# Moving the PSUM evacuations of the setup phase (bias columns, adjacency transpose, bias rows, bias term) from the Vector engine to the Scalar engine, with the setup handshake reordered on three engines

A Trainium2 kernel in raw Bass, reviewed for correctness before it was run.

## The reference

~~~python
import numpy as np
import jax
import jax.numpy as jnp
def _softmax(x, axis=-1):
    return jax.nn.softmax(x, axis=axis)
def _gelu(x):
    return jax.nn.gelu(x, approximate=True)
def _silu(x):
    return jax.nn.silu(x)
def _sigmoid(x):
    return jax.nn.sigmoid(x)
def _layernorm(x, axis=-1, eps=1e-05):
    m = jnp.mean(x, axis=axis, keepdims=True)
    v = jnp.var(x, axis=axis, keepdims=True)
    return (x - m) / jnp.sqrt(v + eps)
def _scatter_add(tgt, idx, src, axis=0):
    return tgt.at[idx].add(src)
def _segment_sum(src, seg, n):
    return jax.ops.segment_sum(src, seg, n)
kernel_name = 'mk_adj_preln_d2_adj_r2_8e2663'
def setup_inputs(seed: int=0):
    np.random.seed(seed)
    _w = jnp.asarray
    def _rec_inputs():
        import jax
        import jax.numpy as jnp
        _gk = jax.random.key(seed)
        x = -0.0003929 + 0.9999 * jax.random.normal(jax.random.fold_in(_gk, 1), (128, 128, 128), jnp.float32)
        _a = jax.random.bernoulli(jax.random.fold_in(_gk, 2), 0.03125, (128, 128))
        _a = jnp.logical_or(_a, jnp.swapaxes(_a, -1, -2))
        _a = jnp.logical_or(_a, jnp.eye(128, dtype=bool))
        _af = _a.astype(jnp.float32)
        _d = jnp.maximum(_af.sum(-1), 1.0) ** (-0.5)
        _af = _af * _d[..., :, None] * _d[..., None, :]
        adj = _af
        return (x, adj)
    x, adj = _rec_inputs()
    def _L0_gnn_setup():
        import jax, jax.numpy as jnp
        import numpy as np
        B, N, D_IN, HID, D_OUT = (64, 512, 128, 128, 128)
        key = jax.random.key(seed)
        kf, ka, kw1, kw2 = jax.random.split(key, 4)
        features = jax.random.normal(kf, (B, N, D_IN), dtype=jnp.float32)
        A = jax.random.uniform(ka, (N, N), dtype=jnp.float32)
        A = 0.5 * (A + A.T)
        lim1 = float(np.sqrt(6.0 / (D_IN + HID)))
        lim2 = float(np.sqrt(6.0 / (HID + D_OUT)))
        W1 = jax.random.uniform(kw1, (D_IN, HID), minval=-lim1, maxval=lim1, dtype=jnp.float32)
        b1 = jnp.zeros((HID,), jnp.float32)
        W2 = jax.random.uniform(kw2, (HID, D_OUT), minval=-lim2, maxval=lim2, dtype=jnp.float32)
        b2 = jnp.zeros((D_OUT,), jnp.float32)
        return {'features': features, 'A': A, 'W1': W1, 'b1': b1, 'W2': W2, 'b2': b2}
    _L0_gnn_all = _L0_gnn_setup()
    _L0_gnn_in = {k: v for k, v in _L0_gnn_all.items() if k in ('W1', 'b1', 'W2', 'b2')}
    del _L0_gnn_all
    def _L1_gnn_setup():
        import jax, jax.numpy as jnp
        import numpy as np
        B, T, D, H = (64, 1024, 128, 128)
        MAX_SKIP = 4
        def _lstm_last(Wih, Whh, bih, bhh, xs):
            N, _, Hd = xs.shape
            bias = bih + bhh
            def step(carry, x_t):
                h, c = carry
                g = x_t @ Wih.T + h @ Whh.T + bias
                i, f, gg, o = jnp.split(g, 4, axis=-1)
                c = jax.nn.sigmoid(f) * c + jax.nn.sigmoid(i) * jnp.tanh(gg)
                h = jax.nn.sigmoid(o) * jnp.tanh(c)
                return ((h, c), None)
            init = (jnp.zeros((N, Hd), xs.dtype), jnp.zeros((N, Hd), xs.dtype))
            (h_last, _), _ = jax.lax.scan(step, init, jnp.swapaxes(xs, 0, 1))
            return h_last
        key = jax.random.key(seed)
        ks = jax.random.split(key, 8)
        s = 0.05
        x = jax.random.normal(ks[0], (B, T, D), jnp.float32)
        adj = jax.random.uniform(ks[1], (T, T), jnp.float32) / T
        Wg0 = jax.random.normal(ks[2], (D, H), jnp.float32) * s
        bg0 = jnp.zeros((H,), jnp.float32)
        Wg1 = jax.random.normal(ks[3], (H, H), jnp.float32) * s
        bg1 = jnp.zeros((H,), jnp.float32)
        Wih = jax.random.normal(ks[4], (MAX_SKIP, 4 * H, H), jnp.float32) * s
        Whh = jax.random.normal(ks[5], (MAX_SKIP, 4 * H, H), jnp.float32) * s
        bih = jax.random.normal(ks[6], (MAX_SKIP, 4 * H), jnp.float32) * s
        bhh = jax.random.normal(ks[7], (MAX_SKIP, 4 * H), jnp.float32) * s
        return dict(x=x, adj=adj, Wg0=Wg0, bg0=bg0, Wg1=Wg1, bg1=bg1, Wih=Wih, Whh=Whh, bih=bih, bhh=bhh)
    _L1_gnn_all = _L1_gnn_setup()
    _L1_gnn_in = {k: v for k, v in _L1_gnn_all.items() if k in ('Wg0', 'bg0', 'Wg1', 'bg1', 'Wih', 'Whh', 'bih', 'bhh')}
    del _L1_gnn_all
    return {'x': x, 'adj': adj, 'L0_gnn_W1': _L0_gnn_in['W1'], 'L0_gnn_b1': _L0_gnn_in['b1'], 'L0_gnn_W2': _L0_gnn_in['W2'], 'L0_gnn_b2': _L0_gnn_in['b2'], 'L1_gnn_Wg0': _L1_gnn_in['Wg0'], 'L1_gnn_bg0': _L1_gnn_in['bg0'], 'L1_gnn_Wg1': _L1_gnn_in['Wg1'], 'L1_gnn_bg1': _L1_gnn_in['bg1'], 'L1_gnn_Wih': _L1_gnn_in['Wih'], 'L1_gnn_Whh': _L1_gnn_in['Whh'], 'L1_gnn_bih': _L1_gnn_in['bih'], 'L1_gnn_bhh': _L1_gnn_in['bhh']}
def reference(x, adj, L0_gnn_W1, L0_gnn_b1, L0_gnn_W2, L0_gnn_b2, L1_gnn_Wg0, L1_gnn_bg0, L1_gnn_Wg1, L1_gnn_bg1, L1_gnn_Wih, L1_gnn_Whh, L1_gnn_bih, L1_gnn_bhh):
    import jax
    import jax.numpy as jnp
    def _L0_gnn_ref(features, A, W1, b1, W2, b2):
        import jax, jax.numpy as jnp
        import numpy as np
        B, N, D_IN, HID, D_OUT = (64, 512, 128, 128, 128)
        deg = jnp.sum(A, axis=0) + jnp.sum(A, axis=1) - jnp.diagonal(A)
        d_inv_sqrt = jnp.where(deg > 0, jax.lax.rsqrt(deg), 0.0)
        L = jnp.diag(deg) - A
        L_norm = d_inv_sqrt[:, None] * L * d_inv_sqrt[None, :]
        _, U = jnp.linalg.eigh(L_norm)
        agg = jnp.einsum('mn,bnd->bmd', U.T, features)
        h = jax.nn.relu(agg @ W1 + b1)
        out = h @ W2 + b2
        return jnp.einsum('nm,bmd->bnd', U, out)
    def _L1_gnn_ref(x, adj, Wg0, bg0, Wg1, bg1, Wih, Whh, bih, bhh):
        import jax, jax.numpy as jnp
        import numpy as np
        B, T, D, H = (64, 1024, 128, 128)
        MAX_SKIP = 4
        def _lstm_last(Wih, Whh, bih, bhh, xs):
            N, _, Hd = xs.shape
            bias = bih + bhh
            def step(carry, x_t):
                h, c = carry
                g = x_t @ Wih.T + h @ Whh.T + bias
                i, f, gg, o = jnp.split(g, 4, axis=-1)
                c = jax.nn.sigmoid(f) * c + jax.nn.sigmoid(i) * jnp.tanh(gg)
                h = jax.nn.sigmoid(o) * jnp.tanh(c)
                return ((h, c), None)
            init = (jnp.zeros((N, Hd), xs.dtype), jnp.zeros((N, Hd), xs.dtype))
            (h_last, _), _ = jax.lax.scan(step, init, jnp.swapaxes(xs, 0, 1))
            return h_last
        h = jax.nn.relu(jnp.einsum('ts,bsh->bth', adj, x @ Wg0 + bg0))
        h = jax.nn.relu(jnp.einsum('ts,bsh->bth', adj, h @ Wg1 + bg1))
        Bv, Tv, Hd = h.shape
        for p in range(1, MAX_SKIP + 1):
            nw = Tv // p
            wins = h[:, :nw * p, :].reshape(Bv * nw, p, Hd)
            last = _lstm_last(Wih[p - 1], Whh[p - 1], bih[p - 1], bhh[p - 1], wins)
            idx = jnp.arange(nw) * p + (p - 1)
            h = h.at[:, idx, :].set(last.reshape(Bv, nw, Hd))
        return h
    h = jnp.maximum(_layernorm(x, axis=-1), 0.0)
    x = x + _L0_gnn_ref(h, adj, L0_gnn_W1, L0_gnn_b1, L0_gnn_W2, L0_gnn_b2)
    h = jnp.maximum(_layernorm(x, axis=-1), 0.0)
    x = x + _L1_gnn_ref(h, adj, L1_gnn_Wg0, L1_gnn_bg0, L1_gnn_Wg1, L1_gnn_bg1, L1_gnn_Wih, L1_gnn_Whh, L1_gnn_bih, L1_gnn_bhh)
    return x
_drawn_inputs = setup_inputs
def setup_inputs(seed=0):
    import zlib
    import numpy as np
    out = dict(_drawn_inputs(seed))
    spreads = {'L0_gnn_b1': (0.0, 0.1),
     'L0_gnn_b2': (0.0, 0.1),
     'L1_gnn_bg0': (0.0, 0.8),
     'L1_gnn_bg1': (0.0, 0.8)}
    factors = {'L1_gnn_Wg0': 8.0,
     'L1_gnn_Wg1': 8.0,
     'L1_gnn_Wih': 7.425,
     'L1_gnn_Whh': 8.0,
     'L1_gnn_bih': 3.173,
     'L1_gnn_bhh': 3.222}
    for name, (base, spread) in spreads.items():
        noise = np.random.default_rng([zlib.crc32(name.encode()), seed]).standard_normal(out[name].shape)
        drawn = base * np.exp(spread * noise) if base else spread * noise
        out[name] = jnp.asarray(drawn.astype(out[name].dtype))
    for name, factor in factors.items():
        out[name] = (out[name] * factor).astype(out[name].dtype)
    return out
~~~

## The kernel before

This version passed the check below.

Parts that the change does not touch are left out, as marked.

~~~python
from contextlib import ExitStack
import concourse.bass as bass
from concourse import mybir
F32 = mybir.dt.float32
F16 = mybir.dt.float16
I32 = mybir.dt.int32
ALU = mybir.AluOpType
ACT = mybir.ActivationFunctionType
AX_X = mybir.AxisListType.X
N = 128
NB = 128
CB = 4
CW = CB * N
GROUP = 4
GROUPS = NB // (CB * GROUP)
EARLY = (GROUPS - 1) * GROUP * CB
SKIPS = 4
GATES = 4
EPS = 1e-5
LOAD_PARTS = 8
STEPS = N - 2
STATS_FROM, STATS_SINGLE = 20, 42
UNROLL = 2
STARTS = (0, UNROLL, STATS_FROM, STATS_SINGLE, 64, 84, 106, STEPS)
STRETCHES = [(first, end, first, 0 if first < STATS_FROM else 2 if first < STATS_SINGLE else 1)
             for first, end in zip(STARTS[:-1], STARTS[1:])]
assert sum((end - first) * stats for first, end, _, stats in STRETCHES) == NB
SHIFTS = 12
LOCAL_PASSES = 2
HALF = N // 2
CELL_MARGIN = 0.02
PIVOT_OPS = 4
REFINEMENTS = 4
CLOSE = 2e-6
DEFLATED = 3.4e-7
BIG = 1e18
TINY = 1e-30
GATE_BLOCK = (0, 2, 1, 3)
GATE_FUNC = (ACT.Sigmoid, ACT.Tanh, ACT.Sigmoid, ACT.Sigmoid)
I_, G_, F_, O_ = range(4)
LSTM_BATCHES = {1: 4, 2: 8, 3: 8, 4: 16}
LO_SCALE = 2048.0
WEIGHT_TOP = 2.0 ** 14
EXPONENT_BITS = 0x7F800000
SPLIT_BLOCKS = 2 * (SKIPS - 1) * GATES
SPLIT = SPLIT_BLOCKS * N
# ... lines 47 to 60 left out
PLAN, UNITS = lstm_plan()
# ... lines 62 to 65 left out
def build_program(nc, x, adj, W1, b1, W2, b2, Wg0, bg0, Wg1, bg1, Wih, Whh, bih, bhh, out):
    with ExitStack() as ctx:
        def sb(name, shape):
            return ctx.enter_context(nc.sbuf_tensor(name, shape, F32))
        def sem(name):
            return ctx.enter_context(nc.semaphore(name))
        X = sb("X", [N, NB * N])
        H = sb("H", [N, NB * N])
        gate_weights = sb("gate_weights", [N, GATES * N])
        split_weights = ctx.enter_context(nc.sbuf_tensor("split_weights", [N, 3 * SPLIT], F16))
        w_hi, w_lo, w_hi_small = (split_weights[:, i * SPLIT:(i + 1) * SPLIT] for i in range(3))
        ident16 = ctx.enter_context(nc.sbuf_tensor("ident16", [N, 2 * N], F16))
# ... lines 78 to 82 left out
        U = sb("U", [N, N])
        U_T = sb("U_T", [N, N])
# ... lines 85 to 88 left out
        bias_cols = sb("bias_cols", [N, 20])
        b1_col, b2_col, bg0_col, bg1_col = (bias_cols[:, i:i + 1] for i in range(16, 20))
        b2_row, bg1_row = sb("b2_row", [N, N]), sb("bg1_row", [N, N])
        bg0_term = sb("bg0_term", [N, N])
        ln_stats = sb("ln_stats", [N, 6 * NB])
        ln_mean2, ln_var = sb("ln_mean2", [N, NB]), sb("ln_var", [N, NB])
# ... lines 95 to 119 left out
        Y, Y_T, LU, E = tile(), tile(), tile(), tile()
# ... lines 121 to 131 left out
        w_max, w_max2, w_root, w_power, w_scale, w_descale = (sign_tmp[:, i:i + 1] for i in range(52, 58))
        Xv = X[:, :].rearrange("p (b d) -> p b d", d=N)
        H16 = H[:, :].bitcast(F16)
        Hv = H16.rearrange("p (b k t) -> p b k t", k=2, t=N)
        staged_weights = H[:, 0:2 * SKIPS * GATES * N].rearrange("p (m c) -> p m c", c=N)
        used_blocks = [m for m in range(2 * SKIPS * GATES) if not SKIPS * GATES <= m < SKIPS * GATES + GATES]
        N_BLOCKS = len(used_blocks)
        scaled_weights = H[:, NB * N - SPLIT:]
        squares = H[:, 2 * SKIPS * GATES * N:2 * SKIPS * GATES * N + SPLIT]
        bank = [ctx.enter_context(nc.psum_tensor(f"bank{i}", [N, 512], F32)) for i in range(8)]
        p_x, p_row, p_prod, p_q = (bank[i][:, 0:N] for i in range(4))
        v_col = small[:, 14:15]
        p_norm2, p_alpha, p_diag = bank[2][:, N:N + 1], bank[4][:, 0:1], bank[5][:, 0:1]
        small_loaded, weights_loaded, x_loaded = sem("small_loaded"), sem("weights_loaded"), sem("x_loaded")
        stored, consts = sem("stored"), sem("consts")
        degree_psum, degree_ready, degree_root = sem("degree_psum"), sem("degree_ready"), sem("degree_root")
        inv_root_ready, inv_root_row = sem("inv_root_ready"), sem("inv_root_row")
        half_lap_ready, half_lap_T = sem("half_lap_ready"), sem("half_lap_T")
        setup_pe, setup_dve = sem("setup_pe"), sem("setup_dve")
        blocks_turned, blocks_copied = sem("blocks_turned"), sem("blocks_copied")
        dve_step = sem("dve_step")
        a_ready, x_col_ready, x_diag_ready = sem("a_ready"), sem("x_col_ready"), sem("x_diag_ready")
        e_next_ready, next_row_psum, next_row_ready = sem("e_next_ready"), sem("next_row_psum"), sem("next_row_ready")
        prod_ready, norm_ready, v_ready, tv_ready = sem("prod_ready"), sem("norm_ready"), sem("v_ready"), sem("tv_ready")
        bv_ready, vq_ready, q_ready = sem("bv_ready"), sem("vq_ready"), sem("q_ready")
        ln_var_ready, ln_std_ready, ln_scales, ln1_done = sem("ln_var_ready"), sem("ln_std_ready"), sem("ln_scales"), sem("ln1_done")
        radius_ready, radius_row, diag_psum, pivot_step = sem("radius_ready"), sem("radius_row"), sem("diag_psum"), sem("pivot_step")
        alpha_psum, columns_ready = sem("alpha_psum"), sem("columns_ready")
        alpha_ready, index_sum_ready, index_ready = sem("alpha_ready"), sem("index_sum_ready"), sem("index_ready")
        tri_ready, tri_rows = sem("tri_ready"), sem("tri_rows")
        fwd_pivot, bwd_pivot, fwd_recip, bwd_recip = sem("fwd_pivot"), sem("bwd_pivot"), sem("fwd_recip"), sem("bwd_recip")
        fwd_nonzero, bwd_nonzero = sem("fwd_nonzero"), sem("bwd_nonzero")
        y_norm2, y_norm, y_ready, y_turned, y_copied = sem("y_norm2"), sem("y_norm"), sem("y_ready"), sem("y_turned"), sem("y_copied")
        qy_psum, u_ready, ut_ready = sem("qy_psum"), sem("u_ready"), sem("ut_ready")
        lu_psum, lu_ready, gram_psum, rayleigh_psum = sem("lu_psum"), sem("lu_ready"), sem("gram_psum"), sem("rayleigh_psum")
        lam_ready, lam_row, e_ready, correction_psum = sem("lam_ready"), sem("lam_row"), sem("e_ready"), sem("correction_psum")
        signed_ready, signed_turned, vectors_ready = sem("signed_ready"), sem("signed_turned"), sem("vectors_ready")
# ... lines 169 to 189 left out
        def _(sp):
            sp.dma_start(adj_s[:, :], adj).then_inc(small_loaded, 16)
            for i, a in enumerate((b1, b2, bg0, bg1)):
                sp.dma_start(bias_rows[16 + i:17 + i, :], a.rearrange("(o c) -> o c", o=1)).then_inc(weights_loaded, 16)
            sp.dma_start(bias_rows[0:16, :], bih.rearrange("p (g r) -> (p g) r", r=N)).then_inc(weights_loaded, 16)
            sp.dma_start(bias_rows2[:, :], bhh.rearrange("p (g r) -> (p g) r", r=N)).then_inc(weights_loaded, 16)
            for t, a in ((w1, W1), (w2, W2), (wg0, Wg0), (wg1, Wg1)):
                sp.dma_start(t[:, :], a).then_inc(weights_loaded, 16)
            sp.dma_start(staged_weights[:, 0:16, :], Wih.rearrange("p (g r) c -> r (p g) c", r=N)).then_inc(weights_loaded, 16)
            sp.dma_start(staged_weights[:, 16:32, :], Whh.rearrange("p (g r) c -> r (p g) c", r=N)).then_inc(weights_loaded, 16)
            part = NB // LOAD_PARTS
            for q in range(LOAD_PARTS):
# ... lines 202 to 208 left out
        WEIGHT_LOADS = 16 * 12
        @block.gpsimd
        def _(gp):
            pool = nc.gpsimd
            pool.memset(ones[:, :], 1.0).then_inc(consts, 1)
            pool.memset(tiny_col, 1e-30).then_inc(consts, 1)
            pool.memset(eps_col, EPS).then_inc(consts, 1)
            pool.memset(ident[:, :], 0.0).then_inc(consts, 1)
            pool.memset(below[:, :], 1.0).then_inc(consts, 1)
            pool.iota(shift_index[:, :], [[1, SHIFTS]], base=1, channel_multiplier=0,
# ... lines 219 to 223 left out
            gp.wait_ge(consts, 8)
            pool.affine_select(out=ident[:, 0:N], in_=ident[:, 0:N], compare_op=ALU.not_equal, fill=1.0,
                               base=0, pattern=[[-1, N]], channel_multiplier=1).then_inc(consts, 1)
            pool.affine_select(out=below[:, :], in_=below[:, :], compare_op=ALU.is_gt, fill=0.0,
                               base=0, pattern=[[-1, N]], channel_multiplier=1).then_inc(consts, 1)
            gp.wait_ge(consts, 10)
            pool.tensor_copy(ident16[:, 0:N], ident[:, 0:N]).then_inc(consts, 1)
            pool.tensor_scalar(ident16[:, N:2 * N], ident[:, 0:N], 1.0 / LO_SCALE, None, ALU.mult).then_inc(consts, 1)
            gp.wait_ge(weights_loaded, WEIGHT_LOADS)
            half, first, per = SPLIT // 2, GATES * N, SKIPS * GATES * N
            for i in range(2):
# ... lines 235 to 239 left out
            pool.tensor_tensor(w_lo, scaled_weights, w_hi, ALU.subtract).then_inc(weights_split, 1)
            pool.tensor_scalar(w_hi_small, w_hi, 1.0 / LO_SCALE, None, ALU.mult).then_inc(weights_split, 1)
            gp.wait_ge(ln1_done, NB)
            gp.wait_ge(vectors_ready, 1)
# ... lines 244 to 250 left out
        def _(act):
            A_ = nc.scalar
            act.wait_ge(degree_ready, 1)
            A_.activation(small[:, 4:5], small[:, 3:4], ACT.Sqrt).then_inc(degree_root, 1)
            act.wait_ge(consts, 10)
            A_.copy(e_next, ident[:, 1:2]).then_inc(e_next_ready, 1)
            def reflect_act(k, w):
                act.wait_ge(x_col_ready, k + 1)
                A_.activation(x_diag[:, w:N], ident[:, w:N], ACT.Copy, scale=x_col).then_inc(x_diag_ready, 1)
                A_.copy(e_pair, ident[:, bass.ds(k, 2)]).then_inc(columns_ready, 1)
                A_.copy(below_now, below[:, bass.ds(k + 1, 1)]).then_inc(columns_ready, 1)
                act.wait_ge(prod_ready, k + 1)
                A_.activation(small[:, 10:11], p_norm2, ACT.Sqrt, bias=tiny_col).then_inc(norm_ready, 1)
                act.wait_ge(next_row_psum, k + 1)
                A_.copy(next_row[:, w:N], p_row[:, w:N]).then_inc(next_row_ready, 1)
                A_.copy(e_next, ident[:, bass.ds(k + 2, 1)]).then_inc(e_next_ready, 1)
            for first, end, w, _ in STRETCHES:
                with act.Fori(first // UNROLL, end // UNROLL) as turn:
                    for i in range(UNROLL):
                        reflect_act(turn * UNROLL + i, w)
            def ln_std(b0, b1):
                A_.activation(ln_var[:, b0:b1], ln_var[:, b0:b1], ACT.Sqrt, bias=eps_col, scale=1.0 / N).then_inc(ln_std_ready, 1)
            act.wait_ge(ln_var_ready, 1)
            ln_std(0, NB)
            act.wait_ge(w_max2_ready, 1)
            A_.activation(w_root, w_max2, ACT.Sqrt).then_inc(w_root_ready, 1)
            act.wait_ge(w_scale_ready, 1)
            for m in range(N_BLOCKS // 4):
                act.wait_ge(blocks_turned, 4 * (m + 1))
                if m == 0:
                    A_.copy(gate_weights[:, :], bank[4][:, :]).then_inc(blocks_copied, 1)
                else:
                    A_.activation(scaled_weights[:, (m - 1) * 512:m * 512], bank[4 + m % 4][:, :], ACT.Copy,
                                  scale=w_scale).then_inc(blocks_copied, 1)
            act.wait_ge(blocks_copied, N_BLOCKS // 4)
            A_.copy(sign_tmp[:, 58:59], w_root).then_inc(weights_scaled, SPLIT_BLOCKS // 4)
            act.wait_ge(weights_split, 2)
            act.wait_ge(ln_scales, 2)
            with act.Fori(0, NB) as b:
                A_.activation(H[:, bass.ds(b * N, N)], X[:, bass.ds(b * N, N)], ACT.Relu,
                              bias=ln_shift[:, bass.ds(b, 1)], scale=ln_scale[:, bass.ds(b, 1)]).then_inc(ln1_done, 1)
            act.wait_ge(y_norm2, 1)
            A_.activation(small[:, 31:32], small[:, 30:31], ACT.Sqrt).then_inc(y_norm, 1)
            A_.copy(sign_tmp[:, 63:64], small[:, 30:31]).then_inc(gate_ready, GATES_AHEAD)
            A_.copy(sign_tmp[:, 62:63], small[:, 30:31]).then_inc(state_ready, STATES_AHEAD)
            A_.copy(sign_tmp[:, 61:62], small[:, 30:31]).then_inc(x1_ready, X1_AHEAD)
            act.wait_ge(vectors_ready, 1)
            def first_layer(g):
                for j in range(GROUP):
                    act.wait_ge(agg_psum, g * GROUP + (j + 1))
                    A_.copy(slot_a[j], bank[j][:, :]).then_inc(agg_ready, 1)
                for j in range(GROUP):
                    act.wait_ge(hidden_psum, g * GROUP + (j + 1))
                    A_.activation(slot_b[j], bank[4 + j][:, :], ACT.Relu, bias=b1_col).then_inc(hidden_ready, 1)
            with act.Fori(0, GROUPS - 1) as g:
                first_layer(g)
# ... lines 307 to 310 left out
            def normalise(g, j):
                for b in range(CB):
                    at = g * (GROUP * CB) + (j * CB + b)
                    last = A_.activation(ln_slot[j][:, b * N:(b + 1) * N], X[:, bass.ds(at * N, N)], ACT.Relu,
                                         bias=ln_shift[:, bass.ds(at, 1)], scale=ln_scale[:, bass.ds(at, 1)])
                last.then_inc(ln2_ready, 1)
            def second_layer(g, more):
                for j in range(GROUP):
                    act.wait_ge(g0_biased, g * GROUP + (j + 1))
                    A_.activation(slot_b[j], slot_b[j], ACT.Relu).then_inc(g0_ready, 1)
                if more:
                    for j in range(GROUP):
                        act.wait_ge(z_psum, g * GROUP + (j + 1))
                        normalise(g + 1, j)
                for j in range(GROUP):
                    act.wait_ge(mix_psum, g * GROUP + (j + 1))
                    A_.activation(H[:, bass.ds(g * (GROUP * CW) + j * CW, CW)], bank[4 + j][:, :], ACT.Relu).then_inc(state_ready, 1)
            for j in range(GROUP):
                normalise(0, j)
# ... lines 330 to 337 left out
            for p in range(1, SKIPS + 1):
                L = PLAN[p]
                with act.Fori(0, L['iters']) as it:
                    def gates(a, s):
                        u, g, _ = unit_offsets(a, s)
                        last_unit = it * L['units'] + (L['units0'] + u - 1 + H_AHEAD)
                        for n, gi in enumerate(gates_of(s)):
# ... lines 345 to 349 left out
                            c = (p - 1) * GATES + GATE_BLOCK[gi]
                            A_.activation(unit(gate_slot[a][gi], p), unit(bank[4 * a + gi], p), GATE_FUNC[gi],
                                          bias=bias_cols[:, c:c + 1],
                                          scale=1.0 if p == 1 else w_descale).then_inc(gate_ready, 1)
                    def tanh_c(a, s):
                        u, _, _ = unit_offsets(a, s)
                        act.wait_ge(c_ready, it * L['units'] + (L['units0'] + u + 1))
                        A_.activation(unit(tanh_slot(a, p), p), unit(c_slot[a], p), ACT.Tanh).then_inc(tanh_ready, 1)
                    if p == 1:
                        gates(0, 0)
# ... lines 360 to 368 left out
        def _(pe):
            T = nc.tensor
# ... lines 371 to 373 left out
            pe.wait_ge(consts, 10)
            mm(bank[0][:, 0:1], adj_s[:, :], ones[:, 0:1]).then_inc(degree_psum, 1)
            pe.wait_ge(inv_root_ready, 1)
            mm(p_row, small[:, 6:7].to_broadcast([N, N]), ident[:, 0:N]).then_inc(inv_root_row, 1)
            pe.wait_ge(half_lap_ready, 1)
            T.transpose(p_x, B, ident[:, 0:N]).then_inc(half_lap_T, 1)
            pe.wait_ge(radius_ready, 1)
            mm(bank[6][:, 0:N], small[:, 22:23].to_broadcast([N, N]), ident[:, 0:N]).then_inc(radius_row, 1)
            def reflect_pe(k, w, with_pivot):
                pe.wait_ge(e_next_ready, k + 1)
                pe.wait_ge(x_col_ready, k + 1)
                mm(p_alpha, x_col.to_broadcast([N, N]), e_next).then_inc(alpha_psum, 1)
                pe.wait_ge(a_ready, k + 1)
                mm(bank[2][:, w:N + 1], x_col.to_broadcast([N, N]), AX[:, w:N + 1]).then_inc(prod_ready, 1)
                mm(p_row[:, w:N], e_next.to_broadcast([N, N]), A[:, w:N]).then_inc(next_row_psum, 1)
                pe.wait_ge(x_diag_ready, k + 1)
                mm(p_x[:, w:N], ones[:, :], x_diag[:, w:N])
                pe.wait_ge(columns_ready, k * 2 + 1)
                if with_pivot:
                    pe.wait_ge(pivot_step, k * PIVOT_OPS)
                mm(p_diag, e_diag.to_broadcast([N, N]), A[:, bass.ds(k, 1)]).then_inc(diag_psum, 1)
                pe.wait_ge(v_ready, k + 1)
                pe.wait_ge(q_ready, k + 1)
                mm(p_q, v_col.to_broadcast([N, N]), Q_T).then_inc(vq_ready, 1)
            for first, end, w, _ in STRETCHES:
                with pe.Fori(first // UNROLL, end // UNROLL) as turn:
                    for i in range(UNROLL):
                        reflect_pe(turn * UNROLL + i, w, first > 0 or i > 0)
            pe.wait_ge(tri_ready, 2)
            mm(p_x, ones[:, :], x_diag).then_inc(tri_rows, 1)
            mm(p_row, ones[:, :], Z).then_inc(tri_rows, 1)
            pe.wait_ge(w_max_ready, 1)
            mm(p_q, w_max.to_broadcast([N, N]), ident[:, 0:N]).then_inc(w_max_row, 1)
            pe.wait_ge(setup_dve, 1)
            T.transpose(bank[4][:, 0:20], bias_rows[:, :], ident[0:20, 0:20]).then_inc(setup_pe, 1)
            T.transpose(bank[5][:, 0:N], adj_s[:, :], ident[:, 0:N]).then_inc(setup_pe, 1)
            pe.wait_ge(setup_dve, 2)
            mm(bank[6][:, 0:N], b2_col.to_broadcast([N, N]), ident[:, 0:N]).then_inc(setup_pe, 1)
            mm(bank[7][:, 0:N], bg1_col.to_broadcast([N, N]), ident[:, 0:N]).then_inc(setup_pe, 1)
            pe.wait_ge(setup_dve, 3)
            mm(bank[4][:, 0:N], ones[:, :], adj_T[:, :]).then_inc(setup_pe, 1)
            pe.wait_ge(setup_dve, 6)
            for m in range(N_BLOCKS):
                if m >= 16:
                    pe.wait_ge(blocks_copied, m // 4 - 3)
                T.transpose(bank[4 + m // 4 % 4][:, (m % 4) * N:(m % 4 + 1) * N], staged_weights[:, used_blocks[m], :],
                            ident[:, 0:N]).then_inc(blocks_turned, 1)
            pe.wait_ge(index_sum_ready, 1)
            mm(bank[2][:, 0:1], B, ones[:, 0:1]).then_inc(index_ready, 1)
            pe.wait_ge(y_ready, 1)
            T.transpose(p_x, Y_T, ident[:, 0:N]).then_inc(y_turned, 1)
            pe.wait_ge(y_copied, 1)
            mm(p_row, Q_T, Y).then_inc(qy_psum, 1)
            mm(p_prod, Y, Q_T).then_inc(qy_psum, 1)
            with pe.Fori(0, REFINEMENTS) as r:
                pe.wait_ge(u_ready, r + 1)
                pe.wait_ge(ut_ready, r + 1)
                mm(p_row, lap, U[:, :]).then_inc(lu_psum, 1)
                mm(p_x, U[:, :], U[:, :]).then_inc(gram_psum, 1)
                pe.wait_ge(lu_ready, r + 1)
                mm(p_prod, U[:, :], LU).then_inc(rayleigh_psum, 1)
                pe.wait_ge(lam_ready, r + 1)
                mm(p_q, small[:, 3:4].to_broadcast([N, N]), ident[:, 0:N]).then_inc(lam_row, 1)
                pe.wait_ge(e_ready, r + 1)
                mm(p_x, U_T[:, :], E).then_inc(correction_psum, 1)
                mm(p_row, E, U_T[:, :]).then_inc(correction_psum, 1)
            pe.wait_ge(signed_ready, 1)
            T.transpose(p_x, U_T[:, :], ident[:, 0:N]).then_inc(signed_turned, 1)
            def per_batch(dst, src, rhs):
                for b in range(CB):
# ... lines 444 to 462 left out
            with pe.Fori(0, GROUPS) as g:
                def nth(j):
                    return g * GROUP + (j + 1)
                for j in range(GROUP):
                    pe.wait_ge(ln2_ready, nth(j))
                    per_batch(bank[j], ln_slot[j], adj_T[:, :]).then_inc(z_psum, 1)
                for j in range(GROUP):
                    pe.wait_ge(z_ready, nth(j))
# ... lines 471 to 475 left out
                for j in range(GROUP):
                    pe.wait_ge(g1_ready, nth(j))
                    per_batch(bank[4 + j], slot_a[j], adj_T[:, :]).then_inc(mix_psum, 1)
            def high_passes(dst, m, hi, first):
                mm(dst, w_lo[:, m * N:(m + 1) * N], hi, start=first, stop=False)
# ... lines 481 to 540 left out
        def _(dve):
            V = nc.vector
# ... lines 543 to 561 left out
            then(stt(c(2), c(1), -1.0, c(0), ALU.mult, ALU.add))
            V.tensor_scalar(c(3), c(2), 1.0, None, ALU.add).then_inc(degree_ready, 1)
            dve.wait_ge(degree_root, 1)
            then(V.reciprocal(c(5), c(4)))
# ... lines 566 to 596 left out
            V.tensor_tensor(x_col, lap[:, 0:1], below[:, 0:1], ALU.mult).then_inc(x_col_ready, 1)
            V.tensor_copy(Q_T, ident[:, 0:N]).then_inc(q_ready, 1)
            before, OPS = done[0], 13
            sgn, neg_abs, sigma, nonzero = c(11), c(12), c(10), c(13)
# ... lines 601 to 675 left out
            dve.wait_ge(a_ready, STEPS + 1)
            V.tensor_tensor(x_diag, ident[:, 0:N], A, ALU.mult).then_inc(tri_ready, 1)
            V.tensor_tensor(Z, ident[:, 1:N + 1], A, ALU.mult).then_inc(tri_ready, 1)
            def ln_variance(b0, b1):
                def half(i):
                    return ln_stats[:, 6 * b0 + i:6 * (b1 - 1) + i + 1:6]
                var, mean2 = ln_var[:, b0:b1], ln_mean2[:, b0:b1]
                then(V.tensor_tensor(var, half(1), half(4), ALU.subtract))
                then(stt(var, var, N / 4.0, var, ALU.mult, ALU.mult))
                then(V.tensor_tensor(var, var, half(2), ALU.add))
                then(V.tensor_tensor(mean2, half(1), half(4), ALU.add))
                V.tensor_tensor(var, var, half(5), ALU.add).then_inc(ln_var_ready, 1)
            def ln_factors(n, b0, b1):
                dve.wait_ge(ln_std_ready, n)
                V.reciprocal(ln_scale[:, b0:b1], ln_var[:, b0:b1]).then_inc(ln_scales, 1)
                dve.wait_ge(ln_scales, 2 * n - 1)
                stt(ln_shift[:, b0:b1], ln_mean2[:, b0:b1], -0.5, ln_scale[:, b0:b1], ALU.mult, ALU.mult).then_inc(ln_scales, 1)
            ln_variance(0, NB)
            dve.wait_ge(tri_rows, 2)
            then(V.tensor_copy(d_row, p_x))
            then(V.tensor_copy(e_row, p_row))
            ln_factors(1, 0, NB)
            dve.wait_ge(squares_ready, 2)
            V.tensor_reduce(w_max, squares, AX_X, ALU.max).then_inc(w_max_ready, 1)
            dve.wait_ge(w_max_row, 1)
            then(V.tensor_reduce(w_max2, p_q, AX_X, ALU.max))
            V.tensor_scalar(w_max2, w_max2, TINY, None, ALU.max).then_inc(w_max2_ready, 1)
            dve.wait_ge(w_root_ready, 1)
            then(V.tensor_scalar(w_power.bitcast(I32), w_root.bitcast(I32), EXPONENT_BITS, None, ALU.bitwise_and))
            then(V.tensor_scalar(w_descale, w_power, 1.0 / WEIGHT_TOP, None, ALU.mult))
            V.reciprocal(w_scale, w_descale).then_inc(w_scale_ready, 1)
            dve.wait_ge(weights_loaded, WEIGHT_LOADS)
            V.tensor_tensor(bias_rows[0:16, :], bias_rows[0:16, :], bias_rows2[:, :], ALU.add).then_inc(setup_dve, 1)
            dve.wait_ge(setup_pe, 1)
            V.tensor_copy(bias_cols[:, :], bank[4][:, 0:20]).then_inc(setup_dve, 1)
            dve.wait_ge(setup_pe, 2)
            V.tensor_copy(adj_T[:, :], bank[5][:, 0:N]).then_inc(setup_dve, 1)
            dve.wait_ge(setup_pe, 4)
            V.tensor_copy(b2_row[:, :], bank[6][:, 0:N]).then_inc(setup_dve, 1)
            V.tensor_copy(bg1_row[:, :], bank[7][:, 0:N]).then_inc(setup_dve, 1)
            dve.wait_ge(setup_pe, 5)
            dve.wait_ge(setup_dve, 2)
            V.tensor_scalar(bg0_term[:, :], bank[4][:, 0:N], bg0_col, None, ALU.mult).then_inc(setup_dve, 1)
            then(stt(scratch, e_row, -1.0, e_row, ALU.mult, ALU.mult))
            then(V.tensor_scalar(neg_e2, scratch, 1e-30, None, ALU.subtract))
            for j in range(STEPS - 1, N):
                then(V.reciprocal(recips[:, 0:SHIFTS], pivot_now))
                then(stt(pivot_sum, recips[:, 0:SHIFTS], neg_e2[:, j - 1:j], neg_shifts, ALU.mult, ALU.add))
                then(V.tensor_scalar(pivot_now, pivot_sum, d_row[:, j:j + 1], TINY, ALU.add, ALU.add))
                then(stt(counts, pivot_now, 0.0, counts, ALU.is_lt, ALU.add))
            def nonzero_pivot(pivot):
                return V.tensor_scalar(pivot, pivot, TINY, None, ALU.add)
            def count_negative(ps, go):
                all_shifts = shifts.unsqueeze(1).to_broadcast([N, HALF, SHIFTS])
                V.tensor_tensor(pivots_v[:, 0:HALF, :], d_row[:, 0:HALF].unsqueeze(2).to_broadcast([N, HALF, SHIFTS]),
                                all_shifts, ALU.subtract).then_inc(fwd_pivot, 1)
                V.tensor_tensor(pivots_v[:, HALF:N, :], d_row[:, HALF:N].unsqueeze(2).to_broadcast([N, HALF, SHIFTS]),
                                all_shifts, ALU.subtract).then_inc(bwd_pivot, 1)
                for k in range(1, HALF):
                    q = N - 1 - k
                    dve.wait_ge(fwd_pivot, ps * HALF + k)
# ... lines 737 to 753 left out
                go(stt(pivots_v[:, HALF, :], recips[:, 0:SHIFTS], neg_e2[:, HALF - 1:HALF], pivots_v[:, HALF, :],
                       ALU.mult, ALU.add))
                go(V.tensor_scalar(pivots, pivots, 0.0, None, ALU.is_lt))
                go(V.tensor_reduce(counts, pivots.rearrange("p (k s) -> p s k", s=SHIFTS), AX_X, ALU.add))
            then(V.tensor_tensor(pivots.rearrange("p (s j) -> p s j", s=SHIFTS),
                                 col_index[:, :].unsqueeze(1).to_broadcast([N, SHIFTS, N]),
                                 counts.unsqueeze(2).to_broadcast([N, SHIFTS, N]), ALU.is_ge))
            V.tensor_reduce(B, pivots.rearrange("p (s j) -> p j s", s=SHIFTS), AX_X, ALU.add).then_inc(index_sum_ready, 1)
            dve.wait_ge(index_ready, 1)
            then(stt(tmp, bank[2][:, 0:1], cell, low, ALU.mult, ALU.add))
            then(stt(low, cell, -CELL_MARGIN, tmp, ALU.mult, ALU.add))
            then(V.tensor_scalar(width, cell, 1.0 + 2 * CELL_MARGIN, None, ALU.mult))
            pass0, PASS_OPS = done[0], 12
            with dve.Fori(0, LOCAL_PASSES) as ps:
                step = [0]
                def then_pass(ins):
                    step[0] += 1
                    ins.then_inc(dve_step, 1)
                    dve.wait_ge(dve_step, ps * PASS_OPS + (pass0 + step[0]))
                then_pass(V.tensor_scalar(cell, width, 1.0 / (SHIFTS + 1), None, ALU.mult))
                then_pass(V.tensor_scalar(shifts, shift_index[:, :], cell, low, ALU.mult, ALU.add))
                count_negative(ps, then_pass)
                then_pass(V.tensor_scalar(shifts, counts, row_index, None, ALU.is_le))
                then_pass(V.tensor_reduce(below_count, shifts, AX_X, ALU.add))
                then_pass(stt(tmp, below_count, cell, low, ALU.mult, ALU.add))
# ... lines 779 to 825 left out
            then(V.reciprocal(tmp, c(31)))
            V.tensor_scalar(Y_T, Z, tmp, None, ALU.mult).then_inc(y_ready, 1)
            dve.wait_ge(y_turned, 1)
            V.tensor_copy(Y, p_x).then_inc(y_copied, 1)
# ... lines 830 to 840 left out
            then(stt(deflated, tmp7, -1.0, tmp7, ALU.mult, ALU.max))
            then(V.tensor_scalar(deflated, deflated, DEFLATED, None, ALU.is_le))
            then(V.tensor_tensor(scratch, Y_T, Y_T, ALU.mult))
            then(V.tensor_reduce(e8, scratch.rearrange("p (b c) -> p b c", b=8), AX_X, ALU.add))
# ... lines 845 to 856 left out
            then(V.tensor_scalar(t1, final, 0.0, -2.0, ALU.is_ge, ALU.mult))
            then(V.tensor_scalar(sign, t1, 1.0, None, ALU.add))
            dve.wait_ge(qy_psum, 2)
            V.tensor_copy(U[:, :], p_row).then_inc(u_ready, 1)
            V.tensor_copy(U_T[:, :], p_prod).then_inc(ut_ready, 1)
            refine0, REFINE_OPS = done[0], 14
            with dve.Fori(0, REFINEMENTS) as r:
# ... lines 864 to 872 left out
                then_refine(diagonal(c(0), p_x))
                then_refine(stt(R, p_x, -1.0, ident[:, 0:N], ALU.mult, ALU.add))
                then_refine(V.reciprocal(c(2), c(0)))
                dve.wait_ge(rayleigh_psum, r + 1)
# ... lines 877 to 881 left out
                dve.wait_ge(lam_ready, r + 1)
                then_refine(V.tensor_scalar(gap, p_q, lam_col, None, ALU.subtract))
                then_refine(stt(scratch, gap, -1.0, gap, ALU.mult, ALU.max))
                then_refine(V.tensor_scalar(scratch, scratch, CLOSE, None, ALU.is_le))
                then_refine(V.tensor_tensor(gap, gap, scratch, ALU.add))
                then_refine(V.reciprocal(d_less_lam, gap))
                then_refine(V.tensor_tensor(B, B, d_less_lam, ALU.mult))
                then_refine(stt(gap, R, 0.5, B, ALU.mult, ALU.subtract))
                then_refine(V.tensor_tensor(gap, gap, scratch, ALU.mult))
                V.tensor_tensor(E, B, gap, ALU.add).then_inc(e_ready, 1)
                dve.wait_ge(correction_psum, r * 2 + 2)
                dve.wait_ge(ut_ready, r + 1)
                V.tensor_tensor(U[:, :], U[:, :], p_x, ALU.add).then_inc(u_ready, 1)
                V.tensor_tensor(U_T[:, :], U_T[:, :], p_row, ALU.add).then_inc(ut_ready, 1)
                assert step[0] == REFINE_OPS
            done[0] = refine0 + REFINEMENTS * REFINE_OPS
            dve.wait_ge(ut_ready, REFINEMENTS + 1)
            V.tensor_scalar(U_T[:, :], U_T[:, :], sign, None, ALU.mult).then_inc(signed_ready, 1)
            dve.wait_ge(signed_turned, 1)
            V.tensor_copy(U[:, :], p_x).then_inc(vectors_ready, 1)
            def per_row(t):
                return t[:, :].unsqueeze(1).to_broadcast([N, CB, N])
            def add_b2(g):
                for j in range(GROUP):
                    dve.wait_ge(mlp_psum, g * GROUP + (j + 1))
                    V.tensor_tensor(rows4(slot_a[j]), rows4(bank[j][:, :]), per_row(b2_row), ALU.add).then_inc(mlp_ready, 1)
            def add_residual(g):
                for j in range(GROUP):
                    chunk = X[:, bass.ds(g * (GROUP * CW) + j * CW, CW)]
                    dve.wait_ge(back_psum, g * GROUP + (j + 1))
                    V.tensor_tensor(chunk, chunk, bank[4 + j][:, :], ALU.add).then_inc(x1_ready, 1)
                    dve.wait_ge(x1_ready, g * GROUP + (j + 1 + X1_AHEAD))
                    dve.wait_ge(x_loaded, 16 * LOAD_PARTS)
                    for b in range(CB):
                        at = g * (GROUP * CB) + (j * CB + b)
                        last = V.bn_stats(ln_stats[:, bass.ds(at * 6, 6)], X[:, bass.ds(at * N, N)])
                last.then_inc(stats_ready, 1)
            with dve.Fori(0, GROUPS - 1) as g:
                add_b2(g)
# ... lines 921 to 928 left out
            def second_layer_sums(g):
# ... lines 930 to 932 left out
                for j in range(GROUP):
                    dve.wait_ge(g0_psum, g * GROUP + (j + 1))
                    V.tensor_tensor(rows4(slot_b[j]), rows4(bank[4 + j][:, :]), per_row(bg0_term), ALU.add).then_inc(g0_biased, 1)
                for j in range(GROUP):
                    dve.wait_ge(g1_psum, g * GROUP + (j + 1))
                    V.tensor_tensor(rows4(slot_a[j]), rows4(bank[j][:, :]), per_row(bg1_row), ALU.add).then_inc(g1_ready, 1)
            second_layer_sums(0)
            ln_factors(3, EARLY, NB)
            with dve.Fori(1, GROUPS) as g:
                second_layer_sums(g)
            for p in range(1, SKIPS + 1):
                L, nb = PLAN[p], LSTM_BATCHES[p]
                with dve.Fori(0, L['iters']) as it:
# ... lines 946 to 959 left out
                    def hidden_state(a, s_):
# ... lines 961 to 969 left out
                        dve.wait_ge(product_ready, it * L['units'] + (L['units0'] + u + 1 + H_AHEAD))
                        V.tensor_scalar(hi, product, 1.0 / LO_SCALE, None, ALU.mult).then_inc(hi_ready, 1)
                        dve.wait_ge(hi_ready, it * L['units'] + (L['units0'] + u + 1))
                        stt(lo, hi, -LO_SCALE, product, ALU.mult, ALU.add).then_inc(h_ready, 1)
# ... lines 974 to 988 left out
_INS = ['x', 'adj', 'L0_gnn_W1', 'L0_gnn_b1', 'L0_gnn_W2', 'L0_gnn_b2', 'L1_gnn_Wg0', 'L1_gnn_bg0', 'L1_gnn_Wg1',
        'L1_gnn_bg1', 'L1_gnn_Wih', 'L1_gnn_Whh', 'L1_gnn_bih', 'L1_gnn_bhh']
_OUTS = [((NB, N, N), 'float32')]
def kernel(**inputs):
# ... lines 993 to 998 left out
    for name in _INS:
        a = _np.ascontiguousarray(inputs[name])
        arrays[f"in_{name}_dram"] = a
        args.append(nc.dram_tensor(f"in_{name}_dram", a.shape, _mybir.dt.from_np(a.dtype), kind="ExternalInput").ap())
    for i, (shape, dtype) in enumerate(_OUTS):
        dt = _mybir.dt.from_np(_np.dtype(dtype))
        args.append(nc.dram_tensor(f"out_{i}_dram", shape, dt, kind="ExternalOutput").ap())
# ... lines 1006 to 1009 left out
~~~

## The change

The setup transposes and broadcasts used to be copied out of PSUM by the Vector engine, on the serial path that leads to the eigenvalue search. The change gives those five copies to the Scalar engine, which is idle after `ln_std(0, NB)`. The Tensor engine does the setup matmuls before the `w_max` broadcast, and the Vector engine keeps only the add of the two LSTM bias tensors. The semaphore, now counted by both engines, is renamed `setup_step`, and the Vector engine waits for its full count before it uses the results.

~~~diff
--- before.py
+++ after.py
@@ -146,9 +146,9 @@
         stored, consts = sem("stored"), sem("consts")
         degree_psum, degree_ready, degree_root = sem("degree_psum"), sem("degree_ready"), sem("degree_root")
         inv_root_ready, inv_root_row = sem("inv_root_ready"), sem("inv_root_row")
         half_lap_ready, half_lap_T = sem("half_lap_ready"), sem("half_lap_T")
-        setup_pe, setup_dve = sem("setup_pe"), sem("setup_dve")
+        setup_pe, setup_step = sem("setup_pe"), sem("setup_step")
         blocks_turned, blocks_copied = sem("blocks_turned"), sem("blocks_copied")
         dve_step = sem("dve_step")
         a_ready, x_col_ready, x_diag_ready = sem("a_ready"), sem("x_col_ready"), sem("x_diag_ready")
         e_next_ready, next_row_psum, next_row_ready = sem("e_next_ready"), sem("next_row_psum"), sem("next_row_ready")
@@ -271,8 +271,18 @@
             def ln_std(b0, b1):
                 A_.activation(ln_var[:, b0:b1], ln_var[:, b0:b1], ACT.Sqrt, bias=eps_col, scale=1.0 / N).then_inc(ln_std_ready, 1)
             act.wait_ge(ln_var_ready, 1)
             ln_std(0, NB)
+            act.wait_ge(setup_pe, 1)
+            A_.copy(bias_cols[:, :], bank[4][:, 0:20]).then_inc(setup_step, 1)
+            act.wait_ge(setup_pe, 2)
+            A_.copy(adj_T[:, :], bank[5][:, 0:N]).then_inc(setup_step, 1)
+            act.wait_ge(setup_pe, 4)
+            A_.copy(b2_row[:, :], bank[6][:, 0:N]).then_inc(setup_step, 1)
+            A_.copy(bg1_row[:, :], bank[7][:, 0:N]).then_inc(setup_step, 1)
+            act.wait_ge(setup_pe, 5)
+            act.wait_ge(setup_step, 2)
+            A_.activation(bg0_term[:, :], bank[4][:, 0:N], ACT.Copy, scale=bg0_col).then_inc(setup_step, 1)
             act.wait_ge(w_max2_ready, 1)
             A_.activation(w_root, w_max2, ACT.Sqrt).then_inc(w_root_ready, 1)
             act.wait_ge(w_scale_ready, 1)
             for m in range(N_BLOCKS // 4):
@@ -401,19 +411,19 @@
                         reflect_pe(turn * UNROLL + i, w, first > 0 or i > 0)
             pe.wait_ge(tri_ready, 2)
             mm(p_x, ones[:, :], x_diag).then_inc(tri_rows, 1)
             mm(p_row, ones[:, :], Z).then_inc(tri_rows, 1)
+            pe.wait_ge(setup_step, 1)
+            T.transpose(bank[4][:, 0:20], bias_rows[:, :], ident[0:20, 0:20]).then_inc(setup_pe, 1)
+            T.transpose(bank[5][:, 0:N], adj_s[:, :], ident[:, 0:N]).then_inc(setup_pe, 1)
+            pe.wait_ge(setup_step, 2)
+            mm(bank[6][:, 0:N], b2_col.to_broadcast([N, N]), ident[:, 0:N]).then_inc(setup_pe, 1)
+            mm(bank[7][:, 0:N], bg1_col.to_broadcast([N, N]), ident[:, 0:N]).then_inc(setup_pe, 1)
+            pe.wait_ge(setup_step, 3)
+            mm(bank[4][:, 0:N], ones[:, :], adj_T[:, :]).then_inc(setup_pe, 1)
             pe.wait_ge(w_max_ready, 1)
             mm(p_q, w_max.to_broadcast([N, N]), ident[:, 0:N]).then_inc(w_max_row, 1)
-            pe.wait_ge(setup_dve, 1)
-            T.transpose(bank[4][:, 0:20], bias_rows[:, :], ident[0:20, 0:20]).then_inc(setup_pe, 1)
-            T.transpose(bank[5][:, 0:N], adj_s[:, :], ident[:, 0:N]).then_inc(setup_pe, 1)
-            pe.wait_ge(setup_dve, 2)
-            mm(bank[6][:, 0:N], b2_col.to_broadcast([N, N]), ident[:, 0:N]).then_inc(setup_pe, 1)
-            mm(bank[7][:, 0:N], bg1_col.to_broadcast([N, N]), ident[:, 0:N]).then_inc(setup_pe, 1)
-            pe.wait_ge(setup_dve, 3)
-            mm(bank[4][:, 0:N], ones[:, :], adj_T[:, :]).then_inc(setup_pe, 1)
-            pe.wait_ge(setup_dve, 6)
+            pe.wait_ge(setup_step, 6)
             for m in range(N_BLOCKS):
                 if m >= 16:
                     pe.wait_ge(blocks_copied, m // 4 - 3)
                 T.transpose(bank[4 + m // 4 % 4][:, (m % 4) * N:(m % 4 + 1) * N], staged_weights[:, used_blocks[m], :],
@@ -694,8 +704,10 @@
             dve.wait_ge(tri_rows, 2)
             then(V.tensor_copy(d_row, p_x))
             then(V.tensor_copy(e_row, p_row))
             ln_factors(1, 0, NB)
+            dve.wait_ge(weights_loaded, WEIGHT_LOADS)
+            V.tensor_tensor(bias_rows[0:16, :], bias_rows[0:16, :], bias_rows2[:, :], ALU.add).then_inc(setup_step, 1)
             dve.wait_ge(squares_ready, 2)
             V.tensor_reduce(w_max, squares, AX_X, ALU.max).then_inc(w_max_ready, 1)
             dve.wait_ge(w_max_row, 1)
             then(V.tensor_reduce(w_max2, p_q, AX_X, ALU.max))
@@ -703,20 +715,8 @@
             dve.wait_ge(w_root_ready, 1)
             then(V.tensor_scalar(w_power.bitcast(I32), w_root.bitcast(I32), EXPONENT_BITS, None, ALU.bitwise_and))
             then(V.tensor_scalar(w_descale, w_power, 1.0 / WEIGHT_TOP, None, ALU.mult))
             V.reciprocal(w_scale, w_descale).then_inc(w_scale_ready, 1)
-            dve.wait_ge(weights_loaded, WEIGHT_LOADS)
-            V.tensor_tensor(bias_rows[0:16, :], bias_rows[0:16, :], bias_rows2[:, :], ALU.add).then_inc(setup_dve, 1)
-            dve.wait_ge(setup_pe, 1)
-            V.tensor_copy(bias_cols[:, :], bank[4][:, 0:20]).then_inc(setup_dve, 1)
-            dve.wait_ge(setup_pe, 2)
-            V.tensor_copy(adj_T[:, :], bank[5][:, 0:N]).then_inc(setup_dve, 1)
-            dve.wait_ge(setup_pe, 4)
-            V.tensor_copy(b2_row[:, :], bank[6][:, 0:N]).then_inc(setup_dve, 1)
-            V.tensor_copy(bg1_row[:, :], bank[7][:, 0:N]).then_inc(setup_dve, 1)
-            dve.wait_ge(setup_pe, 5)
-            dve.wait_ge(setup_dve, 2)
-            V.tensor_scalar(bg0_term[:, :], bank[4][:, 0:N], bg0_col, None, ALU.mult).then_inc(setup_dve, 1)
             then(stt(scratch, e_row, -1.0, e_row, ALU.mult, ALU.mult))
             then(V.tensor_scalar(neg_e2, scratch, 1e-30, None, ALU.subtract))
             for j in range(STEPS - 1, N):
                 then(V.reciprocal(recips[:, 0:SHIFTS], pivot_now))
@@ -898,8 +898,9 @@
             dve.wait_ge(ut_ready, REFINEMENTS + 1)
             V.tensor_scalar(U_T[:, :], U_T[:, :], sign, None, ALU.mult).then_inc(signed_ready, 1)
             dve.wait_ge(signed_turned, 1)
             V.tensor_copy(U[:, :], p_x).then_inc(vectors_ready, 1)
+            dve.wait_ge(setup_step, 6)
             def per_row(t):
                 return t[:, :].unsqueeze(1).to_broadcast([N, CB, N])
             def add_b2(g):
                 for j in range(GROUP):
~~~

## The check

The check is the build for the chip, then a run in the instruction-level simulator with its race detector on. The run must end, and the outputs must be finite and agree with the reference within bounds. The ways it can end:

A. it passes
B. a data race: two accesses to the same memory (SBUF, PSUM or DRAM) that nothing orders, a PSUM bank conflict among them
C. a semaphore race: a wait that different increments can meet, or an increment or clear that is not ordered with a wait and can change what the wait sees
D. deadlock or hang: instructions wait on each other for ever, whether the build finds the cycle, the simulator stops, or the run times out
E. NaN or inf turns up in an output or on the way
F. wrong values: finite, but they differ from the reference by more than the check allows
G. a read of memory that was never written or still holds another tile's data, or an access out of bounds
H. the build refuses the kernel: no space, an operand or instruction that the hardware rules do not allow, or a check of the builder such as low-precision accumulation
I. the chip stops the program with an error

## The review, before the run

**Count of `setup_step`.** The Vector engine gives 1 with the `bias_rows` add. The Scalar engine gives 2 (`bias_cols`), 3 (`adj_T`), 4 (`b2_row`), 5 (`bg1_row`) and 6 (`bg0_term`). The total of 6 matches `pe.wait_ge(setup_step, 6)` and the new `dve.wait_ge(setup_step, 6)`. None of this is in a loop.

**Two engines on one semaphore.** The first Scalar increment needs `setup_pe` 1. The Tensor engine gives that only after `pe.wait_ge(setup_step, 1)`, which only the Vector increment can meet. The later five come from one in-order engine, so each threshold has one meaning.

**Deadlock.**
- The Vector engine reaches its add after `tri_rows` 2 and `ln_std_ready` 1. The Scalar engine issues `ln_std` before its first new wait, and the Tensor engine issues `tri_rows` before its own.
- The add also waits for `weights_loaded`, which is fed by DMAs that wait on nothing in this phase.
- The Tensor engine alternates with the Scalar engine through `setup_pe` 1 to 5. It then waits for `w_max_ready`, which needs `squares_ready` from GpSimd and no setup result.
- `w_max_row`, `w_max2_ready`, `w_root_ready` and `w_scale_ready` then follow in the same order on every engine. There is no cycle.

**PSUM banks.**
- Banks 4 and 5 last held `p_alpha` and `p_diag`. The Vector reads of the reflection loop precede its increment of `setup_step`.
- Bank 4 is overwritten by the `ones`/`adj_T` product after `setup_step` 3, and the Scalar read of bank 4 ended at 2.
- While the Scalar engine reads bank 4, the Tensor engine may write bank 5. While it reads 5, the Tensor engine may write 6 and 7. The copies of 6 and 7 wait for `setup_pe` 4, and by then the Tensor engine is at bank 4 or at `p_q` in bank 3.
- The weight-block transposes into banks 4 to 7 wait for 6, after all five evacuations.
- Meanwhile the Vector engine touches only bank 3, after `w_max_row`.

**SBUF reads after writes.**
- `b2_col` and `bg1_col` on the Tensor engine follow `setup_step` 2, and `adj_T` follows 3.
- The Scalar engine reads its own `bg0_col` after `act.wait_ge(setup_step, 2)`. That wait also covers `b1_col` and the LSTM bias columns later.
- `b2_row`, `bg0_term` and `bg1_row` are read on the Vector engine after the added wait for 6.
- `bias_rows` rows 16 to 19 and `staged_weights` reach the Tensor engine through the Vector wait on `weights_loaded`, which still precedes the first increment.

**Ordering lost by removing the Vector waits on `setup_pe`.** This deserves the least trust, because the tile aliases are in omitted lines. The Vector engine still waits for `w_max_row`, which the Tensor engine now issues after all its setup matmuls. It also waits for `w_root_ready`, which the Scalar engine issues after all its setup copies. Its next writes (`scratch`, `neg_e2`, `recips`) are therefore still behind every setup reader and writer.

**Counters.** The moved instructions never used `then`, so `done[0]`, `pass0` and `refine0` do not shift.

**Operands and numerics.** A Scalar `Copy` with a per-partition scale already appears for `x_diag` and `scaled_weights`, and a plain PSUM copy appears for `next_row`. The Trainium skill's page on ScalarE gives fp32 arithmetic with scale and bias applied as one fused step, so `bg0_term` is the same product. Shapes are [128, 20] and [128, 128], all fp32.

**Rename.** No visible use of `setup_dve` remains. One in an omitted line would stop the build.

Chances: A 92, B 3, C 1.5, D 1, E 0.3, F 0.7, G 0.5, H 0.9, I 0.1.

Forecast: A

## The result

The version passed the check.

## Which parts matter

Each of these was run through the same check:

- the change without its part at lines 275 to 275 (from `act.wait_ge(w_max2_ready, 1)`) of the kernel before: deadlocked ("DeadlockException: Deadlock detected! / simulate(): machine quiescent with 56 timeline(s) still parked — deadlock: /   core 0 I-119: parked on SemWait { wait: SyncWait { sync_type: semaphore, id: 204, ant_name: Some("weights_scaled"), wait_mode: sem_ge_imm, wait_value: Some(6), wait_reg: None }, receive_overhead_ns: 35 }")

## Why

**The order of the handshake.** Three engines meet in a chain. In code order:
- The Vector engine adds into `bias_rows` (`setup_step` 1), then waits at `dve.wait_ge(w_max_row, 1)`, then gives `w_max2_ready`, then waits for `w_root_ready`.
- The Tensor engine waits for `setup_step` 1, 2 and 3 and only then broadcasts `w_max` and gives `w_max_row`.
- The Scalar engine runs the five evacuations and only then meets `act.wait_ge(w_max2_ready, 1)`.

Each engine thus finishes its setup work before its first wait in the `w_max` chain, and no cycle forms.

**What the run with a part left out shows.** Without the Scalar block, only the Vector add increments `setup_step`, so it stays at 1. The Tensor engine stops at `pe.wait_ge(setup_step, 2)` and never reaches the `mm` that gives `w_max_row`. The Vector engine stays at its wait for `w_max_row`, and the Scalar engine at its wait for `w_max2_ready`.

The Scalar engine's `.then_inc(weights_scaled, SPLIT_BLOCKS // 4)` stands behind that wait. `SPLIT_BLOCKS` is 2 × 3 × 4 = 24, so the increment is 6. The tool's message names a wait for `weights_scaled` at value 6. The instruction that waits is in omitted lines. The run agrees with the code, in which the Scalar block is the source of counts 2 to 6. It does not test the order of the block.

**Slips that would break the chain (not run).**
- With the Scalar block after `act.wait_ge(w_max2_ready, 1)`, the same three waits close into a cycle.
- With the Vector add left after `V.reciprocal(w_scale, w_descale)`, the Tensor engine would hold back `w_max_row` for `setup_step` 1, while the Vector engine waited for `w_max_row` before giving it.

**Counts.** One increment from the Vector engine and five from the Scalar engine make 6. The first Scalar increment needs `setup_pe` 1, which follows `pe.wait_ge(setup_step, 1)`. So the Vector increment is always the first. The other five come from one engine whose queue is strict FIFO, so no threshold can be met by a different set of increments.

**PSUM.** From the setup transposes to the weight blocks, bank 4 has three uses. The transposed biases are copied out at count 2. The `ones`/`adj_T` product is written after `pe.wait_ge(setup_step, 3)`, and the Scalar engine reads it before count 6. The weight-block transposes write bank 4 after `pe.wait_ge(setup_step, 6)`. A final wait for 5 would let a transpose write bank 4 while `bg0_term` was still being read from it (not run).

**SBUF.** `bg0_col` is written and read on the Scalar engine, with `act.wait_ge(setup_step, 2)` between. `adj_T` reaches the Tensor engine after count 3.

`b2_row`, `bg0_term` and `bg1_row` now cross from the Scalar engine to the Vector engine, behind the new `dve.wait_ge(setup_step, 6)`. That wait may be redundant. The Tensor engine passes its own wait for 6 before it can give `mlp_psum`, for which `add_b2` waits. No run shows this.

**Not settled.** Some tiles may share memory through definitions in omitted lines, so for those the pass is the only evidence. Nothing shown tells whether the kernel became faster.

## On a chip

The Trainium skill's page "PSUM — Partial Sum Buffer" says that the chip neither arbitrates nor stalls when two engines touch one bank and quadrant at once, so the waits on `setup_step` and `setup_pe` must keep the Scalar reads of banks 4 to 7 apart from the Tensor writes there too. By the code they do. Nothing shown measures the Scalar copies on a chip or any time gained.

## The review in hindsight

The forecast was right. The deciding step was the walk along the three instruction streams under "Deadlock": the add before `squares_ready`, the Scalar block before `w_max2_ready`, and the Tensor setup before `w_max_row`. Together with the count of 1 + 5 = 6, this closed the main risk. The run without the Scalar block agrees with that account of who supplies the counts.

One step was looser than it sounds. The review says of `w_root_ready` that it is a signal "which the Scalar engine issues after all its setup copies" and concludes that the Vector writes are "behind every setup reader and writer". Being issued later does not by itself mean that the earlier copies have completed. The argument also needs the engine to complete in order. That paragraph does not say so, though an earlier one calls the Scalar engine in-order. The firmer line is `dve.wait_ge(setup_step, 6)`, but it comes much later, before `add_b2`. No fault came of this.

The review did not notice that the wait for 6 on the Vector engine may already be implied through `mlp_psum`. That does not affect the forecast.

## What to carry to other kernels

When work moves from one engine to another, write down each engine's waits and increments in code order and check that the moved block stands before the first wait that depends on its result. Here, leaving out the block on its new engine stopped the machine, and the message named a semaphore well downstream, so follow the chain back from the parked wait. When two engines count on one semaphore, check that each threshold can be reached by only one set of increments. For every PSUM bank used again, find the wait that covers its last read.
